# A change to a kernel

A Trainium2 kernel in raw Bass. Each change is traced through the code before it is run; then its result is given, and at the end why.

## The inputs

The reference program's inputs, by name, type and shape:

~~~text
x: float32 [4, 512, 512]
ctx_1024: float32 [4, 512, 256]
L0_xattn_Wq: float32 [128, 256]
L0_xattn_bq: float32 [128]
L0_xattn_Wk: float32 [128, 256]
L0_xattn_bk: float32 [128]
L0_ffn_gate_w: float32 [2048, 512]
L0_ffn_up_w: float32 [2048, 512]
L0_ffn_down_w: float32 [512, 2048]
~~~

## The kernel

This version passes the check below. Parts that the changes do not touch are left out, as marked.

~~~python
from contextlib import ExitStack, contextmanager
import concourse.bass as bass
from concourse import mybir
F32 = mybir.dt.float32
BF16 = mybir.dt.bfloat16
F16 = mybir.dt.float16
I32 = mybir.dt.int32
ALU = mybir.AluOpType
ACT = mybir.ActivationFunctionType
AX = mybir.AxisListType
P = 128
BLOCK = 32
# ... lines 13 to 16 left out
MAGIC_FLOOR = 1.5 * 2 ** 14
# ... lines 18 to 22 left out
def xattn_ffn(nc, x, ctxT, wqT, bq, wkT, bk, gate_w, up_w, down_w, ident, out):
    B, L, H = x.shape
    C = ctxT.shape[1]
    I = gate_w.shape[0]
    LT = L // P
    HT = H // P
    CT = C // P
    IT = I // P
    CH = I // 512
    RT = B * LT
    UNIT = 2048
    GROUPS = UNIT // 512
    RING = LT
    assert L == H == 512 and C % P == 0 and CH == B and HT == B and IT == 4 * GROUPS and RT > 2 * RING
# ... lines 37 to 42 left out
    x1_dram = nc.dram_tensor("x1_dram", (RT, P, H), F32, kind="Internal").ap()
    with ExitStack() as stack:
        def sb(name, shape, dt):
            return stack.enter_context(nc.sbuf_tensor(name, shape, dt))
        def bank(name):
            return stack.enter_context(nc.psum_tensor(name, [P, 512], F32))
        def sem(name):
            return stack.enter_context(nc.semaphore(name))
        gu_hi = sb("gu_hi", [P, HT, 2, CH, 512], F16)
        gu_lo = sb("gu_lo", [P, HT, 2, CH, 512], F16)
        dn_hi = sb("dn_hi", [P, IT, H], F16)
        dn_lo = sb("dn_lo", [P, IT, H], F16)
        X = sb("X", [P, LT, H], F32)
        h = sb("h", [P, RING, UNIT], F32)
        W = [sb(f"W{k}", [P, UNIT], F32) for k in range(3)]
        absW = sb("absW", [P, UNIT], BF16)
# ... lines 59 to 66 stand in the diff
        bq_sb = sb("bq_sb", [P, 1], F32)
# ... lines 68 to 73 stand in the diff
        rscale = sb("rscale", [P, NB], F32)
        dscale = sb("dscale", [P, NB], F32)
        smax = sb("smax", [P, 3], F32)
        umax = sb("umax", [P, 3], F32)
        pow2 = sb("pow2", [P, 1], F32)
        rpow2 = sb("rpow2", [P, 1], F32)
        unscale = sb("unscale", [P, 3, 4], F32)
        now_unscale = sb("now_unscale", [P, 2], F32)
        stats = sb("stats", [P, LT, 6], F32)
        mv = sb("mv", [P, LT, 2], F32)
        veps = sb("veps", [P, LT], F32)
        rstd = sb("rstd", [P, LT], F32)
        nmean = sb("nmean", [P, LT], F32)
        nmr = sb("nmr", [P, LT], F32)
        mhalf = sb("mhalf", [P, LT], F32)
        pool_idle = sb("pool_idle", [P, 4], F32)
        dve_idle = sb("dve_idle", [P, 1], F32)
        nmax = sb("nmax", [P, LT], F32)
        esum = sb("esum", [P, LT], F32)
        rsum = sb("rsum", [P, LT], F32)
# ... lines 94 to 100 stand in the diff
        hpow2 = sb("hpow2", [P, 1], F32)
        hrpow2 = sb("hrpow2", [P, 1], F32)
        odown = sb("odown", [P, 1 + RING, HT], F32)
        ctx_sb = R1
        XT = R1
        qT, kT = R2[:, 0, :], R2[:, 1, :]
# ... lines 107 to 114 stand in the diff
        G = [bank(f"G{i}") for i in range(4)]
        TB = [bank(f"TB{i}") for i in range(2)]
        AB = [bank(f"AB{i}") for i in range(2)]
        consts_in = sem("consts_in")
        x_in = sem("x_in")
        ctx_in = sem("ctx_in")
        w_in = [sem(f"w_in{k}") for k in range(3)]
        x1_written = sem("x1_written")
# ... lines 123 to 127 left out
        const_ready = sem("const_ready")
# ... lines 129 to 138 left out
        xm_taken = sem("xm_taken")
# ... lines 140 to 149 left out
        turned = sem("turned")
        hi_ready = sem("hi_ready")
        rest_ready = sem("rest_ready")
        lo_ready = sem("lo_ready")
        xs_ready = sem("xs_ready")
        xr_ready = sem("xr_ready")
        xnorm_ready = sem("xnorm_ready")
        xv_ready = sem("xv_ready")
        xabs_ready = sem("xabs_ready")
# ... lines 159 to 166 stand in the diff
        silu_ready = sem("silu_ready")
        h_ready = sem("h_ready")
# ... lines 169 to 174 stand in the diff
            def __init__(self, s):
                self.s, self.base, self.n, self.turn, self.each = s, 0, 0, 0, 0
            def done(self, instruction):
                instruction.then_inc(self.s, 1)
                self.n += 1
            @property
            def value(self):
                return self.turn * self.each + (self.base + self.n)
            def enter(self, turn, each):
                self.base, self.n, self.turn, self.each = self.base + self.n, 0, turn, each
            def leave(self, turns):
                assert self.n == self.each, (self.n, self.each)
                self.base, self.n, self.turn, self.each = self.base + turns * self.each, 0, 0, 0
        ROWS0 = 2
        def unit(b, k):
            return (0, 1, 3)[k] if isinstance(b, int) and b == 0 else 3 * b + (k + 1)
        UNITS = 3 * B + 1
        def rows0_half(half):
            return (rows0[:, half * UNIT // 2:(half + 1) * UNIT // 2], slice(half * NB // 2, (half + 1) * NB // 2))
        def group(u, g):
            return g % 2, 4 * u + g
        def unit_part(gu, dn, k, g, b):
            if k < 2:
                return gu[:, g, k, b, :]
            return dn[:, 4 * g:4 * g + 4, bass.ds(b * P, P)]
        FIRST, LAST = RING, RT - 1
        def run_slots(slot, fori):
            slot(FIRST, result=False)
            with fori(FIRST + 1, LAST) as r:
                slot(r)
# ... lines 205 to 211 stand in the diff
            return odown[:, j - TAIL + 1 if isinstance(j, int) and j >= TAIL else 0, :]
        block = stack.enter_context(nc.Block())
        @block.sync
        def _(sp):
            def load_unit(b, k):
                rows = (gate_rows, up_rows, down_rows)[k]
                dst = W[k][:, :] if k == 2 else W[k][:, :].rearrange("p (t n) -> p t n", n=H)
                sp.dma_start(dst, rows[b]).then_inc(w_in[k], 16)
            def store_rows(b):
                sp.wait_ge(xm_taken, LT * b + LT)
                sp.dma_start(x1_dram[bass.ds(b * LT, LT)].rearrange("t p h -> p t h"), X[:, :, :]).then_inc(x1_written, 16)
            def loads(b):
                sp.wait_ge(turned, group(unit(b - 1, 0), 4)[1])
                load_unit(b, 0)
                sp.wait_ge(xm_ready, LT * b)
                sp.dma_start(ctx_sb[:, :, :], ctx_cols[b]).then_inc(ctx_in, 16)
                store_rows(b - 1)
                sp.wait_ge(turned, group(unit(b - 1, 1), 4)[1])
                load_unit(b, 1)
                sp.wait_ge(x1_written, 16 * b)
                if isinstance(b, int):
                    sp.wait_ge(rows0_ready, LT)
                sp.dma_start(X[:, :, :], x_rows[b]).then_inc(x_in, 16)
                sp.wait_ge(turned, group(unit(b - 1, 2), 4)[1])
# ... lines 236 to 238 left out
            for dst, src in ((wq_sb[:, :, :], wqT.rearrange("(t p) d -> p t d", p=P)),
                             (wk_sb[:, :, :], wkT.rearrange("(t p) d -> p t d", p=P)),
                             (bq_sb[:, :], bq), (bk_sb[:, :], bk), (idf[:, :], ident)):
                sp.dma_start(dst, src).then_inc(consts_in, 16)
            sp.dma_start(X[:, :, :], x_rows[0]).then_inc(x_in, 16)
# ... lines 244 to 248 left out
            sp.wait_ge(turned, group(unit(B - 1, 0), 4)[1])
            sp.dma_start(row_in, x1_dram[FIRST]).then_inc(row_loaded, 16)
# ... lines 251 to 261 left out
            def next_row(r):
                sp.wait_ge(xnorm_ready, r - FIRST)
                load_row(r)
            next_row(FIRST + 1)
            with sp.Fori(FIRST + 2, RT) as r:
                next_row(r)
                store_out(r - (FIRST + 2))
                load_residual(r - (FIRST + 1))
            with sp.Fori(RT - FIRST - 2, RT - 1) as j:
                store_out(j)
                load_residual(j + 1)
            store_out(RT - 1)
        @block.gpsimd
        def _(pool):
            own = Steps(pool_step)
            def carry_wait(n):
                nc.gpsimd.tensor_tensor(pool_idle[:, n:n + 1], mhalf[:, 0:1], mhalf[:, 0:1], ALU.mult)
            def inverse_std(m, n, ready):
# ... lines 280 to 284 left out
                nc.gpsimd.tensor_tensor(nmr[:, 0:n], nmean[:, 0:n], rstd[:, 0:n], ALU.mult).then_inc(ready, 1)
            def unit_max(b, k):
                pool.wait_ge(smax_ready, 3 * b + (k + 1))
                carry_wait(1 + k)
                nc.gpsimd.partition_all_reduce(umax[:, k:k + 1], smax[:, k:k + 1], P,
                                               bass.bass_isa.ReduceOp.max).then_inc(umax_ready, 1)
# ... lines 291 to 299 left out
            with pool.Fori(1, B) as b:
# ... lines 301 to 303 left out
                carry_wait(0)
# ... lines 305 to 308 left out
            with pool.Fori(0, RT - FIRST) as n:
                own.enter(n, 3)
                pool.wait_ge(xs_ready, n + 1)
                carry_wait(0)
# ... lines 313 to 315 left out
        def _(pe):
            def turn4(dst, tiles):
                for j, t in enumerate(tiles):
                    last = pe.matmul(dst[:, j * P:(j + 1) * P], t, idf[:, :], is_transpose=True,
                                     start=(j == 0), stop=(j == 3))
                return last
            def turn_group(u, g, tiles):
                which, n = group(u, g)
                if not isinstance(n, int) or n >= 2:
                    pe.wait_ge(lo_ready, n - 1)
                turn4(TB[which], tiles).then_inc(turned, 1)
            def subtract_hi(u, g, hi):
                which, n = group(u, g)
                pe.wait_ge(hi_ready, n + 1)
                pe.matmul(TB[which][:, :], neg_id[:, :], hi, start=False, stop=True,
                          skip_group_check=True).then_inc(rest_ready, 1)
            def half_products(n, g, tile, chunk):
                dst = G[2 * n[0] + g]
                m = 0
                for j in range(HT):
                    for a, w in ((xT_hi, gu_hi), (xT_hi, gu_lo), (xT_lo, gu_hi)):
                        last = pe.matmul(dst[:, :], a[:, tile, j * P:(j + 1) * P], w[:, j, g, chunk, :],
                                         start=(m == 0), stop=(m == 3 * HT - 1))
                        m += 1
                last.then_inc((gate_ready, up_ready)[g], 1)
            def turn_unit(b, k):
                u = unit(b, k)
                pe.wait_ge(wd_ready, u + 1)
                for pair in range(GROUPS // 2):
                    for g in (2 * pair, 2 * pair + 1):
                        if k < 2:
                            tiles = [W[k][:, t * H + g * P:t * H + (g + 1) * P] for t in range(4)]
                        else:
                            tiles = [W[k][:, (4 * g + t) * P:(4 * g + t + 1) * P] for t in range(4)]
# ... lines 350 to 354 left out
            def turn(b, attention=True, products=True):
                taken = 14 * b
                nothing = iter(())
                def half(r, g):
                    if products:
                        if r == 0 and g == 0:
                            pe.wait_ge(lo_ready, group(3 * b - 1, 4)[1])
                        if g == 0:
                            pe.wait_ge(h_ready, LT * b + (r - LT + 1))
# ... lines 364 to 367 left out
                def project(i):
                    w = (wq_sb, wk_sb)[i]
                    pe.wait_ge(ctx_in, 16 * b + 16)
                    if not isinstance(b, int):
                        pe.wait_ge(xm_taken, LT * b + (i - 1))
                    for t in range(CT):
                        last = pe.matmul(AB[i][:, :], w[:, t, :], ctx_sb[:, t, :], start=(t == 0), stop=(t == CT - 1))
                    last.then_inc(att_ready, 1)
# ... lines 376 to 379 left out
                def turn_probs(nt):
                    pe.wait_ge(att_taken, taken + (nt + 7))
                    pe.wait_ge(probs_ready, LT * b + (nt + 1))
                    turn4(AB[nt % 2], [probs[:, nt, j * P:(j + 1) * P] for j in range(HT)]).then_inc(att_ready, 1)
                def turn_rows(lt):
                    if lt < 2:
                        pe.wait_ge(att_taken, taken + (lt + 5))
                    else:
                        pe.wait_ge(xm_taken, LT * b + (lt - 1))
                    pe.wait_ge(xn_ready, LT * b + (lt + 1))
                    turn4(AB[lt % 2], [xn[:, lt % 2, j * P:(j + 1) * P] for j in range(HT)]).then_inc(att_ready, 1)
                def attend_rows(lt, tiles=range(HT)):
                    if tiles[0] == 0:
                        pe.wait_ge(att_taken, taken + max(lt + 11, 12))
                    for j in tiles:
                        last = pe.matmul(AB[lt % 2][:, :], XT[:, lt % 2, j * P:(j + 1) * P], AT[:, j, :],
                                         start=(j == 0), stop=(j == HT - 1))
                    if tiles[-1] == HT - 1:
                        last.then_inc(xm_ready, 1)
                down = turn_unit(b - 1, 2) if products else nothing
                gate, up = (turn_unit(b, 0), turn_unit(b, 1)) if attention else (nothing, nothing)
# ... lines 401 to 407 left out
                next(down, None)
                half(1, 1)
                next(down, None)
# ... lines 411 to 413 left out
                next(down, None)
                attend(turn_rows, 0)
                attend(turn_rows, 1)
                next(down, None)
# ... lines 418 to 420 left out
                if products:
# ... lines 422 to 424 left out
                if products:
# ... lines 426 to 432 left out
                if not products:
                    next(gate)
                if not attention:
                    pe.wait_ge(xm_taken, RT)
                    turn_row(FIRST)
                half(3, 0)
                if products:
                    next(up, None)
                attend(attend_rows, 2)
                if products:
                    next(up, None)
                attend(attend_rows, 3, range(HT // 2))
                if products:
                    next(up, None)
# ... lines 447 to 460 stand in the diff
                for t in (2 * pair, 2 * pair + 1):
                    turn_group(ROWS0, t, [rows0[:, t * H + j * P:t * H + (j + 1) * P] for j in range(HT)])
                for t in (2 * pair, 2 * pair + 1):
# ... lines 464 to 491 stand in the diff
                def products(c):
# ... lines 493 to 542 stand in the diff
                act.wait_ge(ready, count)
                nc.scalar.activation(dst, src, func, **kw).then_inc(signal, 1)
            def split_unit(u, dst, as_tiles=False, at_once=2):
                for first in range(0, GROUPS, at_once):
                    for part, ready, signal in ((0, turned, hi_ready), (1, rest_ready, lo_ready)):
                        for g in range(first, first + at_once):
                            which, n = group(u, g)
                            src = TB[which][:, :]
                            if as_tiles:
                                src = src.rearrange("p (j n) -> p j n", n=P)
                            take(dst(part, g), src, ready, n + 1, signal)
                        yield
            def split_weight(b, k):
                return split_unit(unit(b, k), lambda part, g: unit_part(*((gu_hi, dn_hi), (gu_lo, dn_lo))[part], k, g, b),
                                  as_tiles=(k == 2))
            def unit_abs(u, v):
                if not isinstance(u, int) or u > 0:
# ... lines 560 to 566 left out
            def turn(b, attention=True, products=True):
                nothing = iter(())
                def silu_tile(r):
                    if products:
                        if r == 0:
                            act.wait_ge(unscale_ready, b)
                        silu_of(LT * b + (r - LT), r % 2, now_unscale[:, 0:1])
                def attend(step, *args):
                    if attention:
                        step(*args)
                def take_projection(i):
                    take((qT, kT)[i], AB[i][:, :], att_ready, 10 * b + (i + 1), att_taken,
                         func=ACT.Identity, bias=(bq_sb, bk_sb)[i][:, 0:1])
                def exponentials(nt):
                    act.wait_ge(nmax_ready, LT * b + (nt + 1))
                    nc.scalar.activation(probs[:, nt, :], AB[nt % 2][:, :], ACT.Exp, bias=nmax[:, nt:nt + 1],
                                         accum_out=esum[:, nt:nt + 1]).then_inc(att_taken, 1)
                def take_probs(nt):
                    take(AT[:, :, nt * P:(nt + 1) * P], AB[nt % 2][:, :].rearrange("p (j n) -> p j n", n=P),
                         att_ready, 10 * b + (nt + 5), att_taken)
                def normalize(lt):
                    if lt == 0:
                        act.wait_ge(rstd_ready, b + 1 if isinstance(b, int) and b == 0 else b + 2)
                    nc.scalar.activation(xn[:, lt % 2, :], X[:, lt, :], ACT.Identity,
                                         scale=rstd[:, lt:lt + 1], bias=nmr[:, lt:lt + 1]).then_inc(xn_ready, 1)
                def take_rows(lt):
                    take(XT[:, lt % 2, :], AB[lt % 2][:, :], att_ready, 10 * b + (lt + (3 if lt < 2 else 7)), att_taken)
                down = split_weight(b - 1, 2) if products else nothing
                gate, up = (split_weight(b, 0), split_weight(b, 1)) if attention else (nothing, nothing)
                def abs_of(k):
                    if attention:
                        unit_abs(unit(b, k), W[k][:, :])
                if not attention:
                    silu_tile(0)
                    normalize_row(FIRST)
# ... lines 602 to 613 stand in the diff
                attend(take_projection, 0)
                attend(take_projection, 1)
                abs_of(0)
                next(down, None)
                attend(exponentials, 0)
                attend(exponentials, 1)
                next(down, None)
# ... lines 621 to 624 left out
                next(down, None)
                attend(take_rows, 0)
                attend(take_rows, 1)
                next(down, None)
                attend(take_probs, 0)
                attend(take_probs, 1)
                if products:
# ... lines 632 to 634 left out
                if products:
# ... lines 636 to 642 left out
                if products:
# ... lines 644 to 649 left out
                if products:
# ... lines 651 to 663 left out
                for _ in up:
                    pass
            def normalize_rows0():
                act.wait_ge(rstd_ready, 2)
                for lt in range(LT):
                    nc.scalar.activation(rows0[:, lt * H:(lt + 1) * H], X[:, lt, :], ACT.Identity,
                                         scale=rstd[:, lt:lt + 1], bias=nmr[:, lt:lt + 1]).then_inc(rows0_ready, 1)
            def rows0_absolutes(half):
                ready, count, done = ((rows0_v, 1, rows0_abs), (wv_ready, ROWS0 + 1, wabs_ready))[half]
                act.wait_ge(wabs_used, ROWS0)
                act.wait_ge(ready, count)
# ... lines 675 to 678 left out
            turn(0, products=False)
            rows0_absolutes(1)
            for _ in split_unit(ROWS0, lambda part, t: (xT_hi, xT_lo)[part][:, t, :]):
                pass
            unit_abs(unit(0, 2), W[2][:, :])
            with act.Fori(1, B) as b:
                turn(b)
            def normalize_row(r):
                act.wait_ge(xr_ready, r - (FIRST - 1))
                nc.scalar.activation(xw, row_in, ACT.Identity,
                                     scale=rstd[:, 0:1], bias=nmr[:, 0:1]).then_inc(xnorm_ready, 1)
# ... lines 690 to 731 stand in the diff
            def carry_wait():
                dve.tensor_copy(dve_idle[:, :], bq_sb[:, :])
            def then(instruction):
                own.done(instruction)
                dve.wait_ge(dve_step, own.value)
# ... lines 737 to 740 left out
            def block_scales(src, am, sc):
                then(dve.tensor_reduce(am, blocks(src), AX.X, ALU.max, apply_absolute_value=True))
                then(dve.tensor_scalar(sc, am, 1.0 / FP8_MAX, TINY, ALU.mult, ALU.max))
# ... lines 744 to 746 left out
            def round_e4m3(v, av, read=None):
                then(dve.scalar_tensor_tensor(v, av, MAGIC_FLOOR, v, ALU.max, ALU.add))
                last = dve.scalar_tensor_tensor(v, av, MAGIC_FLOOR, v, ALU.max, ALU.subtract)
                if read is None:
                    then(last)
                else:
                    last.then_inc(read[0], 1)
                    dve.wait_ge(*read)
            def row_stats(n):
                for lt in range(LT):
                    last = dve.bn_stats(stats[:, lt, :], X[:, lt, :])
                then(last)
                if not isinstance(n, int):
                    carry_wait()
                for lt in range(LT):
                    last = dve.bn_aggr(mv[:, lt, :], stats[:, lt, :])
                last.then_inc(stats_ready, 1)
            def unit_scale(b, k):
                dve.wait_ge(w_in[k], 16 * b + 16)
                then(dve.tensor_reduce(amax[:, :], blocks(W[k][:, :]), AX.X, ALU.max, apply_absolute_value=True))
                yield
                then(dve.tensor_scalar(scale[:, k, :], amax[:, :], 1.0 / FP8_MAX, TINY, ALU.mult, ALU.max))
                dve.tensor_reduce(smax[:, k:k + 1], scale[:, k, :], AX.X, ALU.max).then_inc(smax_ready, 1)
                then(dve.reciprocal(rscale[:, :], scale[:, k, :]))
                dve.tensor_tensor(blocks(W[k][:, :]), blocks(W[k][:, :]), each_block(rscale[:, :]),
                                  ALU.mult).then_inc(wv_ready, 1)
                yield
            def unit_round(b, k):
# ... lines 775 to 777 left out
                dve.tensor_scalar(unscale[:, k, bass.ds(b, 1)], pow2[:, :], 1.0 / ROOM,
# ... lines 779 to 782 left out
                round_e4m3(W[k][:, :], absW[:, :], (wabs_used, u + 1))
                yield
                dve.tensor_tensor(blocks(W[k][:, :]), blocks(W[k][:, :]), each_block(dscale[:, :]),
                                  ALU.mult).then_inc(wd_ready, 1)
                yield
            def all_of(steps):
                for _ in steps:
                    pass
            def hidden_of(n, pair, dst, factor):
                dve.wait_ge(silu_ready, n + 1)
# ... lines 793 to 798 stand in the diff
                        hidden_of(LT * b + (r - LT), r % 2, h[:, r, bass.ds((b - 1) * 512, 512)], now_unscale[:, 1:2])
                def add_attention(lt):
                    dve.wait_ge(xm_ready, LT * b + (lt + 1))
                    dve.tensor_tensor(X[:, lt, :], X[:, lt, :], AB[lt % 2][:, :], ALU.add).then_inc(xm_taken, 1)
                def row_max(nt):
                    dve.wait_ge(energy_ready, LT * b + (nt + 1))
                    dve.tensor_reduce(nmax[:, nt:nt + 1], AB[nt % 2][:, :], AX.X, ALU.max, negate=True).then_inc(nmax_ready, 1)
                def divide_rows():
                    dve.wait_ge(att_taken, 14 * b + 6)
                    then(dve.reciprocal(rsum[:, :], esum[:, :]))
# ... lines 809 to 823 stand in the diff
                        pass
                    hidden_tile(3)
                    return
                all_of(unit_scale(b, 0))
                gate = unit_round(b, 0)
                if products:
# ... lines 830 to 835 left out
                if products:
# ... lines 837 to 839 left out
                    up = unit_scale(b, 1)
# ... lines 841 to 844 left out
                    down = unit_scale(b, 2)
                    next(down)
                    next(up)
                    add_attention(0)
                    hidden_tile(1)
                    hidden_tile(2)
                    add_attention(1)
                    next(up)
                    next(down)
                    down = unit_round(b, 2)
                    next(down)
                    add_attention(2)
# ... lines 857 to 872 stand in the diff
                    add_attention(3)
# ... lines 874 to 887 stand in the diff
            for half, (abs_ready, count, done) in enumerate(((rows0_abs, 1, rows0_d), (wabs_ready, ROWS0 + 1, wd_ready))):
                rows, cols = rows0_half(half)
                dve.wait_ge(abs_ready, count)
                round_e4m3(rows, absW[:, half * UNIT // 2:(half + 1) * UNIT // 2],
# ... lines 892 to 898 stand in the diff
                turn(b)
                own.leave(B - 1)
            def stats_of_row(r):
                dve.wait_ge(row_loaded, 16 * (r - (FIRST - 1)))
                then(dve.bn_stats(xstats[:, :], row_in))
                if not isinstance(r, int):
                    carry_wait()
# ... lines 906 to 912 stand in the diff
            def round_row(r):
# ... lines 914 to 920 stand in the diff
                yield
                then(dve.tensor_scalar(scale[:, 0, :], amax[:, :], 1.0 / FP8_MAX, TINY, ALU.mult, ALU.max))
                then(dve.tensor_reduce(smax[:, 0:1], scale[:, 0, :], AX.X, ALU.max))
# ... lines 924 to 931 stand in the diff
                hw = hidden_rows(j)
                dve.wait_ge(habs_ready, j + 1)
                round_e4m3(hw, absW[:, :])
                then(dve.tensor_scalar(odown_of(j), unscale[:, 2, :], hpow2[:, 0:1], 1.0 / ROOM, ALU.mult, ALU.mult))
                dve.tensor_tensor(blocks(hw), blocks(hw), each_block(dscale[:, :]), ALU.mult).then_inc(hd_ready, 1)
            def result_of(j):
                dve.wait_ge(residual_loaded, 16 * j + 16)
                dve.wait_ge(down_ready, j + 1)
                for n in range(HT):
                    cols = slice(n * P, (n + 1) * P)
                    last = dve.scalar_tensor_tensor(row_out[:, cols], down_bank(j)[:, cols], odown_of(j)[:, n:n + 1],
                                                    row_out[:, cols], ALU.mult, ALU.add)
                last.then_inc(down_taken, 1)
            turn(B, attention=False)
            def slot(r, result=True, last=False):
                def chunk(c):
                    hidden_of(4 * r + c, c % 2, h[:, r % RING, c * 512:(c + 1) * 512], unscale[:, 1, c:c + 1])
                if result:
                    result_of(r - (RING + 1))
                    dve.wait_ge(down_taken, r - RING)
                round_hidden(r - RING)
# ... lines 953 to 971 stand in the diff
                    own.enter(r - first, SLOT_STEPS)
# ... lines 973 to 990 stand in the diff
    import numpy as np
    import concourse.bacc as bacc
    from concourse.bass_utils import run_bass_kernel_spmd
    arrays = {
        "x": np.ascontiguousarray(x),
# ... lines 996 to 1012 left out
~~~

## The check

Each version is built for the chip and then run in the instruction-level simulator with its race detector on. The run must end, and the outputs must be finite and agree with the reference within bounds. A version can fail by a data race, a semaphore race, a deadlock, NaN or inf, wrong values, a read of memory that it has not written, or a refusal by the build. The simulator fills memory that was never written with NaN and refuses most reads of bytes that still belong to an earlier tile.

## Change 1, to the kernel above

~~~diff
--- before.py
+++ after.py
@@ -59,8 +59,7 @@
         AT = sb("AT", [P, HT, 512], F32)
         R1 = sb("R1", [P, 2, 512], F32)
         R2 = sb("R2", [P, 2, 512], F32)
-        xT_hi = sb("xT_hi", [P, RING + 1, 512], F16)
-        xT_lo = sb("xT_lo", [P, RING + 1, 512], F16)
+        xT = sb("xT", [P, 2, RING + 1, 512], F16)
         silu = sb("silu", [P, 2, 512], F32)
         wq_sb = sb("wq_sb", [P, CT, P], F32)
         wk_sb = sb("wk_sb", [P, CT, P], F32)
@@ -68,6 +67,7 @@
         bk_sb = sb("bk_sb", [P, 1], F32)
         idf = sb("idf", [P, P], F32)
         neg_id = sb("neg_id", [P, P], F16)
+        idh = sb("idh", [P, P], F16)
         NB = UNIT // BLOCK
         amax = sb("amax", [P, NB], F32)
         scale = sb("scale", [P, 3, NB], F32)
@@ -94,7 +94,7 @@
         xstats = sb("xstats", [P, 6], F32)
         xmv = sb("xmv", [P, 2], F32)
         XB = H // BLOCK
-        xamax = sb("xamax", [P, XB], F32)
+        xamax = sb("xamax", [P, NB], F32)
         xscale = sb("xscale", [P, NB], F32)
         xrscale = sb("xrscale", [P, XB], F32)
         xdscale = sb("xdscale", [P, XB], F32)
@@ -107,8 +107,9 @@
         xn = R2
         probs = h[:, :, 3 * 512:]
         rows0 = h[:, 0, :]
-        hT_hi = AT[:, 0:2, :].bitcast(F16).rearrange("p a n -> p (a n)")
-        hT_lo = AT[:, 2:4, :].bitcast(F16).rearrange("p a n -> p (a n)")
+        hT = AT[:, :, :].bitcast(F16).rearrange("p g (a n) -> p g a n", a=2)
+        x_parts = X[:, 0, :].bitcast(F16).rearrange("p (a n) -> p a n", a=2)
+        xT_hi, xT_lo = xT[:, 0, :, :], xT[:, 1, :, :]
         xw = R2[:, 0, :]
         absX = R1[:, 0, :].bitcast(BF16)[:, 0:512]
         row_in, row_out = W[0][:, 0:H], X[:, 1, :]
@@ -159,8 +160,8 @@
         xd_ready = sem("xd_ready")
         x_turned = sem("x_turned")
         xhi_ready = sem("xhi_ready")
-        xrest_ready = sem("xrest_ready")
         xlo_ready = sem("xlo_ready")
+        xT_ready = sem("xT_ready")
         gate_ready = sem("gate_ready")
         unscale_ready = sem("unscale_ready")
         up_ready = sem("up_ready")
@@ -169,6 +170,8 @@
         hv_ready = sem("hv_ready")
         habs_ready = sem("habs_ready")
         hd_ready = sem("hd_ready")
+        hhi_ready = sem("hhi_ready")
+        hlo_ready = sem("hlo_ready")
         down_ready = sem("down_ready")
         down_taken = sem("down_taken")
         class Steps:
@@ -205,7 +208,10 @@
             slot(LAST, last=True)
         TAIL = RT - RING
         def hidden_rows(j):
-            return W[(2, 0, 1, 2)[j - TAIL] if isinstance(j, int) and j >= TAIL else 1][:, :]
+            return W[0 if isinstance(j, int) and j == TAIL else 1][:, :]
+        def hidden_parts(j):
+            which = 0 if isinstance(j, int) and j > TAIL and (j - TAIL) % 2 else 2
+            return W[which][:, :].bitcast(F16).rearrange("p (a n) -> p a n", a=2)
         def down_bank(j):
             return AB[(j - TAIL + 1) % 2 if isinstance(j, int) and j >= TAIL else 0]
         def odown_of(j):
@@ -447,14 +453,12 @@
                 attend(attend_rows, 3, range(HT // 2, HT))
                 if products:
                     next(up, None)
-                if not attention:
-                    subtract_row_hi(FIRST)
                 half(3, 1)
                 for part in (gate, up):
                     for _ in part:
                         pass
             pe.wait_ge(consts_in, 80)
-            pe.wait_ge(const_ready, 1)
+            pe.wait_ge(const_ready, 2)
             turn(0, products=False)
             for pair, (done, count) in enumerate(((rows0_d, 1), (wd_ready, ROWS0 + 1))):
                 pe.wait_ge(done, count)
@@ -464,28 +468,29 @@
                     subtract_hi(ROWS0, t, xT_hi[:, t, :])
             with pe.Fori(1, B) as b:
                 turn(b)
+            def turn_parts(bank, parts, tiles):
+                for a in range(2):
+                    for j, t in enumerate(tiles):
+                        c = (4 * a + j) * P
+                        last = pe.matmul(bank[:, :].bitcast(F16)[:, c:c + P], parts[:, a, t * P:(t + 1) * P], idh[:, :],
+                                         is_transpose=True, start=(c == 0), stop=(c == 7 * P))
+                return last
             def turn_row(r):
-                pe.wait_ge(xd_ready, r - (FIRST - 1))
-                turn4(AB[1], [xw[:, j * P:(j + 1) * P] for j in range(HT)]).then_inc(x_turned, 1)
-            def subtract_row_hi(r):
-                pe.wait_ge(xhi_ready, r - (FIRST - 1))
-                pe.matmul(AB[1][:, :], neg_id[:, :], xT_hi[:, RING, :], start=False, stop=True,
-                          skip_group_check=True).then_inc(xrest_ready, 1)
+                pe.wait_ge(xlo_ready, r - (FIRST - 1))
+                turn_parts(AB[1], x_parts, range(HT)).then_inc(x_turned, 1)
             turn(B, attention=False)
             def turn_hidden(j, g):
-                hw = hidden_rows(j)
-                turn_group(j + UNITS, g, [hw[:, (4 * g + t) * P:(4 * g + t + 1) * P] for t in range(4)])
-            def rest(j, g):
-                subtract_hi(j + UNITS, g, hT_hi[:, g * 512:(g + 1) * 512])
-            def down_part(j, g, part):
-                if part == 1:
-                    pe.wait_ge(lo_ready, group(j + UNITS, g)[1] + 1)
+                which, n = group(j + UNITS, g)
+                pe.wait_ge(lo_ready, n - 1)
+                turn_parts(TB[which], hidden_parts(j), range(4 * g, 4 * g + 4)).then_inc(turned, 1)
+            def down_group(j, g):
+                pe.wait_ge(lo_ready, group(j + UNITS, g)[1] + 1)
                 for k in range(4 * g, 4 * g + 4):
-                    for a, w in ((((hT_hi, dn_hi), (hT_hi, dn_lo)), ((hT_lo, dn_hi),))[part]):
-                        last = pe.matmul(down_bank(j)[:, :], a[:, k * P:(k + 1) * P], w[:, k, :],
-                                         start=(g == 0 and part == 0 and k == 0 and w is dn_hi),
-                                         stop=(g == 3 and part == 1 and k == IT - 1))
-                if g == 3 and part == 1:
+                    cols = slice((k - 4 * g) * P, (k - 4 * g + 1) * P)
+                    for a, w in ((0, dn_hi), (0, dn_lo), (1, dn_hi)):
+                        last = pe.matmul(down_bank(j)[:, :], hT[:, g, a, cols], w[:, k, :],
+                                         start=(k == 0 and a == 0 and w is dn_hi), stop=(k == IT - 1 and a == 1))
+                if g == 3:
                     last.then_inc(down_ready, 1)
             def slot(r, result=True, last=False):
                 j = r - RING
@@ -493,50 +498,36 @@
                     pe.wait_ge(h_ready, 4 * r + (c + 1))
                     half_products((c % 2,), 0, RING, c)
                     half_products((c % 2,), 1, RING, c)
-                def down(g):
-                    down_part(j, g, 0)
-                    down_part(j, g, 1)
-                pe.wait_ge(xlo_ready, r - (FIRST - 1))
+                pe.wait_ge(xT_ready, r - (FIRST - 1))
                 for c in range(3):
                     products(c)
-                pe.wait_ge(hd_ready, r - (RING - 1))
+                pe.wait_ge(hlo_ready, r - (RING - 1))
                 turn_hidden(j, 0)
                 turn_hidden(j, 1)
                 products(3)
-                rest(j, 0)
-                rest(j, 1)
                 if not last:
                     turn_row(r + 1)
                 if result:
                     pe.wait_ge(down_taken, r - RING)
-                down(0)
+                down_group(j, 0)
                 turn_hidden(j, 2)
+                down_group(j, 1)
                 turn_hidden(j, 3)
-                if not last:
-                    subtract_row_hi(r + 1)
-                down(1)
-                rest(j, 2)
-                rest(j, 3)
-                down(2)
-                down(3)
+                down_group(j, 2)
+                down_group(j, 3)
             run_slots(slot, pe.Fori)
             groups = [(j, g) for j in range(TAIL, RT) for g in range(GROUPS)]
+            def turn_next(j, g):
+                if g == 0:
+                    pe.wait_ge(hlo_ready, j + 1)
+                turn_hidden(j, g)
+            turn_next(*groups[0])
             for n, (j, g) in enumerate(groups):
-                if n == 0:
-                    pe.wait_ge(hd_ready, j + 1)
-                    turn_hidden(j, g)
-                    rest(j, g)
+                if n + 1 < len(groups):
+                    turn_next(*groups[n + 1])
                 if g == 0 and j > TAIL:
                     pe.wait_ge(down_taken, j - 1)
-                down_part(j, g, 0)
-                if n + 1 < len(groups):
-                    following = groups[n + 1]
-                    if following[1] == 0:
-                        pe.wait_ge(hd_ready, following[0] + 1)
-                    turn_hidden(*following)
-                down_part(j, g, 1)
-                if n + 1 < len(groups):
-                    rest(*following)
+                down_group(j, g)
         @block.scalar
         def _(act):
             def take(dst, src, ready, count, signal, func=ACT.Copy, **kw):
@@ -602,12 +593,12 @@
                     next(down)
                     row_abs(FIRST)
                     next(down)
+                    row_hi(FIRST)
                     silu_tile(1)
                     next(down)
                     next(down)
                     silu_tile(2)
-                    take_row(FIRST, 0)
-                    take_row(FIRST, 1)
+                    take_row(FIRST)
                     silu_tile(3)
                     return
                 silu_tile(0)
@@ -690,42 +681,62 @@
             def row_abs(r):
                 act.wait_ge(xv_ready, r - (FIRST - 1))
                 nc.scalar.activation(absX, xw, ACT.Abs, scale=MAGIC).then_inc(xabs_ready, 1)
-            def take_row(r, part):
-                dst, ready, signal = ((xT_hi, x_turned, xhi_ready), (xT_lo, xrest_ready, xlo_ready))[part]
-                take(dst[:, RING, :], AB[1][:, :], ready, r - (FIRST - 1), signal)
+            def row_hi(r):
+                act.wait_ge(xd_ready, r - (FIRST - 1))
+                nc.scalar.activation(x_parts[:, 0, :], xw, ACT.Copy).then_inc(xhi_ready, 1)
+            def take_row(r):
+                take(xT[:, :, RING, :], AB[1][:, :].bitcast(F16).rearrange("p (a n) -> p a n", a=2),
+                     x_turned, r - (FIRST - 1), xT_ready)
             turn(B, attention=False)
             def hidden_abs(j):
                 act.wait_ge(hv_ready, j + 1)
                 nc.scalar.activation(absW[:, :], hidden_rows(j), ACT.Abs, scale=MAGIC).then_inc(habs_ready, 1)
-            def split_hidden(j, each=False):
-                return split_unit(j + UNITS, lambda part, g: (hT_hi, hT_lo)[part][:, g * 512:(g + 1) * 512],
-                                  at_once=1 if each else 2)
+            def hidden_hi(j, turned_before):
+                act.wait_ge(hd_ready, j + 1)
+                act.wait_ge(turned, 4 * turned_before + 4 * (UNITS + 1))
+                nc.scalar.activation(hidden_parts(j)[:, 0, :], hidden_rows(j), ACT.Copy).then_inc(hhi_ready, 1)
+            def take_hidden(j, g):
+                which, n = group(j + UNITS, g)
+                take(hT[:, g, :, :], TB[which][:, :].bitcast(F16).rearrange("p (a n) -> p a n", a=2),
+                     turned, n + 1, lo_ready)
             def slot(r, result=True, last=False):
-                hidden_abs(r - RING)
-                split = split_hidden(r - RING)
+                j = r - RING
+                hidden_abs(j)
                 silu_of(4 * r, 0, unscale[:, 0, 0:1])
+                hidden_hi(j, j - 1)
                 silu_of(4 * r + 1, 1, unscale[:, 0, 1:2])
-                if not last:
-                    normalize_row(r + 1)
                 if last:
                     hidden_abs(TAIL)
+                else:
+                    normalize_row(r + 1)
                 silu_of(4 * r + 2, 0, unscale[:, 0, 2:3])
-                next(split)
+                take_hidden(j, 0)
+                take_hidden(j, 1)
                 if not last:
                     row_abs(r + 1)
+                    row_hi(r + 1)
                 silu_of(4 * r + 3, 1, unscale[:, 0, 3:4])
-                next(split)
                 if not last:
-                    take_row(r + 1, 0)
-                next(split)
-                if not last:
-                    take_row(r + 1, 1)
-                next(split)
+                    take_row(r + 1)
+                take_hidden(j, 2)
+                take_hidden(j, 3)
             run_slots(slot, act.Fori)
-            for j in range(TAIL, RT):
-                for step, _ in enumerate(split_hidden(j, each=True)):
-                    if step == (0, 2, 2, -1)[j - TAIL]:
-                        hidden_abs(j + 1)
+            hidden_hi(TAIL, TAIL - 1)
+            take_hidden(TAIL, 0)
+            hidden_abs(TAIL + 1)
+            take_hidden(TAIL, 1)
+            take_hidden(TAIL, 2)
+            hidden_hi(TAIL + 1, TAIL - 1)
+            take_hidden(TAIL, 3)
+            for j in range(TAIL + 1, RT):
+                take_hidden(j, 0)
+                if j + 1 < RT:
+                    hidden_abs(j + 1)
+                take_hidden(j, 1)
+                take_hidden(j, 2)
+                if j + 1 < RT:
+                    hidden_hi(j + 1, j - 1)
+                take_hidden(j, 3)
         @block.vector
         def _(dve):
             own = Steps(dve_step)
@@ -793,6 +804,10 @@
                 dve.wait_ge(up_ready, n + 1)
                 dve.scalar_tensor_tensor(dst, G[2 * pair + 1][:, :], factor, silu[:, pair, :],
                                          ALU.mult, ALU.mult).then_inc(h_ready, 1)
+            def keep_unscale(b):
+                dve.wait_ge(h_ready, LT * b + 2)
+                dve.tensor_copy(now_unscale[:, :], unscale[:, 0:2, bass.ds(b, 1)]).then_inc(unscale_ready, 1)
+                dve.wait_ge(unscale_ready, b + 1)
             def turn(b, attention=True, products=True):
                 def hidden_tile(r):
                     if products:
@@ -809,15 +824,12 @@
                     for nt in range(LT):
                         dve.tensor_scalar(probs[:, nt, :], probs[:, nt, :], rsum[:, nt:nt + 1], None,
                                           ALU.mult).then_inc(probs_ready, 1)
-                if products:
-                    dve.wait_ge(h_ready, LT * b + (2 - LT))
-                    dve.tensor_copy(now_unscale[:, :], unscale[:, 0:2, bass.ds(b - 1, 1)]).then_inc(unscale_ready, 1)
-                    dve.wait_ge(unscale_ready, b)
                 if not attention:
                     stats_of_row(FIRST)
                     hidden_tile(0)
                     scale_row(FIRST)
                     round_row(FIRST)
+                    row_lo(FIRST)
                     hidden_tile(1)
                     hidden_tile(2)
                     for _ in scale_hidden(0):
@@ -857,16 +869,19 @@
                     add_attention(3)
                     next(down)
                     hidden_tile(3)
+                    keep_unscale(b)
                 else:
+                    down = unit_scale(b, 2)
                     for nt in range(LT):
                         row_max(nt)
                     divide_rows()
                     all_of(gate)
-                    add_attention(0)
                     up = unit_scale(b, 1)
                     next(up)
+                    add_attention(0)
                     add_attention(1)
                     next(up)
+                    next(down)
                     up = unit_round(b, 1)
                     next(up)
                     add_attention(2)
@@ -874,14 +889,16 @@
                     dve.wait_ge(xm_taken, LT)
                     row_stats(0)
                     next(up)
+                    return down
             dve.wait_ge(consts_in, 80)
             dve.tensor_scalar(neg_id[:, :], idf[:, :], -1.0, None, ALU.mult).then_inc(const_ready, 1)
+            dve.tensor_copy(idh[:, :], idf[:, :]).then_inc(const_ready, 1)
             dve.sem_inc(h_ready, 2)
-            turn(0, products=False)
+            down = turn(0, products=False)
             for half, ready in enumerate((rows0_v, wv_ready)):
                 dve.wait_ge(rows0_ready, 2 * half + 2)
                 rows, cols = rows0_half(half)
-                block_scales(rows, amax[:, cols], xscale[:, cols])
+                block_scales(rows, xamax[:, cols], xscale[:, cols])
                 dve.tensor_scalar(dscale[:, cols], xscale[:, cols], -X_SCALE, None, ALU.mult)
                 then(dve.reciprocal(rscale[:, cols], xscale[:, cols]))
                 dve.tensor_tensor(blocks(rows), blocks(rows), each_block(rscale[:, cols]), ALU.mult).then_inc(ready, 1)
@@ -892,7 +909,8 @@
                            (wabs_used, ROWS0 + 1) if half else None)
                 dve.tensor_tensor(blocks(rows), blocks(rows), each_block(dscale[:, cols]), ALU.mult).then_inc(done, 1)
             dve.wait_ge(wd_ready, ROWS0 + 1)
-            all_of(unit_scale(0, 2))
+            keep_unscale(0)
+            next(down)
             all_of(unit_round(0, 2))
             with dve.Fori(1, B) as b:
                 own.enter(b - 1, TURN_STEPS)
@@ -906,7 +924,7 @@
                 dve.bn_aggr(xmv[:, :], xstats[:, :]).then_inc(xs_ready, 1)
             def scale_row(r):
                 dve.wait_ge(xnorm_ready, r - (FIRST - 1))
-                block_scales(xw, xamax[:, :], xscale[:, 0:XB])
+                block_scales(xw, xamax[:, 0:XB], xscale[:, 0:XB])
                 dve.tensor_scalar(xdscale[:, :], xscale[:, 0:XB], -X_SCALE, None, ALU.mult)
                 then(dve.reciprocal(xrscale[:, :], xscale[:, 0:XB]))
                 dve.tensor_tensor(blocks(xw), blocks(xw), each_block(xrscale[:, :]), ALU.mult).then_inc(xv_ready, 1)
@@ -914,7 +932,14 @@
                 dve.wait_ge(xabs_ready, r - (FIRST - 1))
                 round_e4m3(xw, absX)
                 dve.tensor_tensor(blocks(xw), blocks(xw), each_block(xdscale[:, :]), ALU.mult).then_inc(xd_ready, 1)
-            def scale_hidden(j, turned_before=None):
+            def row_lo(r):
+                dve.wait_ge(xhi_ready, r - (FIRST - 1))
+                dve.tensor_tensor(x_parts[:, 1, :], xw, x_parts[:, 0, :], ALU.subtract).then_inc(xlo_ready, 1)
+            def hidden_lo(j):
+                dve.wait_ge(hhi_ready, j + 1)
+                parts = hidden_parts(j)
+                dve.tensor_tensor(parts[:, 1, :], hidden_rows(j), parts[:, 0, :], ALU.subtract).then_inc(hlo_ready, 1)
+            def scale_hidden(j):
                 rows = h[:, j % RING, :]
                 hw = hidden_rows(j)
                 then(dve.tensor_reduce(amax[:, :], blocks(rows), AX.X, ALU.max, apply_absolute_value=True))
@@ -924,8 +949,8 @@
                 power_of_two(hpow2[:, :], hrpow2[:, :], smax[:, 0:1])
                 dve.tensor_scalar(dscale[:, :], scale[:, 0, :], hrpow2[:, 0:1], -ROOM, ALU.mult, ALU.mult)
                 then(dve.reciprocal(rscale[:, :], scale[:, 0, :]))
-                if turned_before is not None:
-                    dve.wait_ge(turned, 4 * turned_before + 4 * (UNITS + 1))
+                if not isinstance(j, int) or j not in (0, TAIL):
+                    dve.wait_ge(hlo_ready, j)
                 dve.tensor_tensor(blocks(hw), blocks(rows), each_block(rscale[:, :]), ALU.mult).then_inc(hv_ready, 1)
                 yield
             def round_hidden(j):
@@ -953,19 +978,22 @@
                 if not last:
                     stats_of_row(r + 1)
                 chunk(0)
+                hidden_lo(r - RING)
                 chunk(1)
                 if last:
                     all_of(scale_hidden(TAIL))
                     round_hidden(TAIL)
                     chunk(2)
+                    hidden_lo(TAIL)
                     all_of(scale_hidden(TAIL + 1))
                     chunk(3)
                 else:
                     scale_row(r + 1)
                     chunk(2)
                     round_row(r + 1)
+                    row_lo(r + 1)
                     chunk(3)
-                    all_of(scale_hidden(r - (RING - 1), turned_before=r - RING))
+                    all_of(scale_hidden(r - (RING - 1)))
             @contextmanager
             def fori(first, end):
                 with dve.Fori(first, end) as r:
@@ -973,18 +1001,21 @@
                     yield r
                     own.leave(end - first)
             run_slots(slot, fori)
-            scale_14 = scale_hidden(TAIL + 2, turned_before=TAIL - 1)
-            next(scale_14)
+            first = scale_hidden(TAIL + 2)
+            next(first)
             round_hidden(TAIL + 1)
             result_of(TAIL - 1)
-            next(scale_14)
-            scale_15 = scale_hidden(TAIL + 3, turned_before=TAIL)
-            next(scale_15)
+            hidden_lo(TAIL + 1)
+            next(first)
+            second = scale_hidden(TAIL + 3)
+            next(second)
             result_of(TAIL)
             round_hidden(TAIL + 2)
-            next(scale_15)
             result_of(TAIL + 1)
+            hidden_lo(TAIL + 2)
+            next(second)
             round_hidden(TAIL + 3)
+            hidden_lo(TAIL + 3)
             result_of(TAIL + 2)
             result_of(TAIL + 3)
 def kernel(x, ctx_1024, L0_xattn_Wq, L0_xattn_bq, L0_xattn_Wk, L0_xattn_bk, L0_ffn_gate_w, L0_ffn_up_w, L0_ffn_down_w):
~~~

### Trace

1. The diff in order:
- xT joins xT_hi and xT_lo in one F16 tensor; idh is new; xamax grows from XB to NB columns.
- hT re-views AT as [P,4,2,512]. x_parts is a new F16 view of X[:,0,:].
- Semaphores: xrest_ready goes; xT_ready, hhi_ready and hlo_ready come.
- hidden_rows uses W[0] or W[1]; hidden_parts uses W[2] or W[0].
- PE: const_ready reaches 2; F16 transposes of both parts go into AB[1] and TB; down_group replaces down_part and rest.
- ACT: row_hi, take_row, hidden_hi and take_hidden; new slot and tail order.
- DVE: keep_unscale; W[2]'s scale starts inside turn(0); row_lo and hidden_lo; hlo_ready replaces the turned wait in scale_hidden.

2. Space. xT and hT are neutral. idh adds 256 bytes and xamax adds 192 bytes, so growth is 448 bytes per partition. That is small, and the three new views add nothing.

3. Constants. DVE increments const_ready once for neg_id and once for idh, and PE waits for 2. The idh copy reads idf after consts_in reaches 80. This closes.

4. Does keep_unscale count right? The initial increment makes h_ready 2. keep_unscale(0) waits for 2 and raises unscale_ready to 1; ACT in turn(1) needs 1. At the end of turn(1), h_ready is 6 and the wait is 4*1+2 = 6; unscale_ready becomes 2. turn(3) leaves 4, which turn(4) needs. All four silu reads of now_unscale precede the fourth h_ready increment, so the overwrite is ordered.

5. Does early W[2] scaling clobber amax? In turn(0) the second `next(up)` reads amax inside a `then(...)`. `next(down)` overwrites it afterwards. The rows0 scales now use xamax, so amax holds W[2]'s maxima until the second `next(down)`. wv_ready order stays rows0 = 3, then W[2] = 4. This closes.

6. F16 transposes. Eight outputs of 128 F16 values are 8*256 = 2048 bytes, one bank. Each has unit step, even length and a 4-byte aligned start, the form in which the Trainium skill's PSUM page says every element of a 2-byte transpose lands at its own address. ACT reads the bank as F16, and reads may have any dtype. idh matches the input dtype.

7. TB and hT reuse. turn_hidden waits `lo_ready, n - 1`, so group n-2 has been taken from the same TB. take_hidden(j,g) overwrites hT[:,g] after `turned, n + 1`. PE issued that transpose after down_group(j-1,g), and PE matmuls complete in program order as the TensorE page states. down_group then waits for lo_ready n+1. In the tail only one group is turned ahead, so the same waits serve.

8. W buffers, first trip. hidden_parts(0) is W[2]. hidden_hi(0,-1) waits `turned >= 4*UNITS`, so all weight units have been turned. For a middle j, the wait is for the turns of j-1, so W[2] is free. scale_hidden(j) rewrites W[1] after hlo_ready j, which follows hidden_hi and hidden_lo of j-1.

9. W buffers, tail (TAIL = 12). Rows 12 use W[0] with parts W[2]; rows 13 use W[1] with parts W[0]. hidden_hi(13) waits for hd_ready 14, which DVE reaches after hidden_lo(12) has read W[0]. Row 14 uses W[1] after hlo_ready 14, and its parts W[2] after the turns of row 12. Row 15's parts W[0] wait for the turns of row 13. These close.

10. Progress in slot 4. DVE row_lo(5) needs ACT row_hi(5), which needs xd_ready from round_row(5). ACT first takes hidden groups 0 and 1, turned by PE after hlo_ready 1. PE's turn_row(5) comes after products(3); DVE emits row_lo(5) before chunk(3). ACT's fourth silu precedes take_row(5). No cycle appears. In turn(B), PE's turn_row(FIRST) precedes half(3,0), and ACT's take_row precedes silu_tile(3), which is consistent.

11. Who owns X[:,0,:] when x_parts is first written? The final batch leaves X to be stored by `sp.dma_start(x1_dram[...], X[:, :, :]).then_inc(x1_written, 16)` in store_rows(3). In-loop calls are store_rows(b-1), so b = 3 stores only batch 2. The batch-3 store must come after the loop. Lines 251 to 261 are left out. Could it sit ahead of line 250 instead? Lines 244 to 248 lie between the x_rows[0] load and the row_in load; what they hold is not printed, though they must at least carry the loop over loads, and probably the remaining first loads. Even an early store would have to have read X before x_parts is first written.

12. The chain to the first write is printed. `sp.dma_start(row_in, x1_dram[FIRST])` follows only the printed wait on turned for unit (3,0). Row 4 belongs to batch 1, whose store was already awaited within loads, so this load needs nothing of the batch-3 store. row_loaded 16 lets DVE compute stats; pool follows on xs_ready; ACT normalizes row 4 into R2; DVE scales and rounds it and raises xd_ready to 1. ACT then runs `act.wait_ge(xd_ready, 1)` and writes `x_parts[:, 0, :]`, the first half of X[:,0,:]. DVE row_lo writes the other half after xhi_ready.

13. Does any other link carry x1_written 64 to ACT or DVE? Up to row_hi(FIRST), ACT's turn(B) waits on unscale_ready, turned, rest_ready, gate_ready, xr_ready, xv_ready and xd_ready. DVE's waits before row_lo are row_loaded, up_ready, silu_ready, xnorm_ready and xabs_ready. PE waits for `xm_taken, RT`, which shows that the additions are finished, not that the DMA has read X. residual_loaded would carry such an order, since row_out is X[:,1,:] loaded by SP, but the first result_of comes in slot 5, after both writes. Previously X[:,0,:] was not written in this phase.

14. So the DMA's read of X[:,0,:] and ACT's F16 write have no ordering in the printed lines. The DMA page makes the completion semaphore the author's only evidence that a DMA is done. That is a data race at the first row_hi. Later x_parts writes have their own chain: row_hi(5) follows x_turned for row 4 through ACT's take_row(4).

15. AB[1] at the boundary: PE waits for xm_taken 16 before turn_row(4). The last slot turns no row, so AB[1] is free for row 12's sum. This closes.

16. Ranking: the one fault found is the unordered reuse of X[:,0,:] against the final x1 store. Counts, banks and W rotation hold. The reserve is that an unseen SP line before the row_in load might await that store. The forecast is a data race.

Verdict before the run: it fails with a data race (chance of passing: 19 in 100).

### Result

The version failed with a data race.

~~~text
RaceCondition: Single-core race (core 0)
WRITE(X) without proper synchronization with prior op READ(X) that updates x1_written to 64, but this WRITE only waited on x1_written >= 48. The prior op is SDMA packets on HWDGE queue of SP (qSPDynamicHW) engines 0,1,2,3,4,5,6,7,8,9,10,11,12,13,14,15 (#29 on engine 0).
Prior Instruction I-139 :  SP DMACopy wait:S[xm_taken]>=16 out=[dt.float32@x1_dram_set+786432:[[512, 128], [65536, 4], [1, 512]]] in=[dt.float32@X_set:[[2048, 128], [512, 4], [1, 512]]] queue=qSPDynamicHW mode=Copy oob_is_err=True cce_op=AluOpType.bypass single_packet=False ant_dge_precooked=True  update:S[x1_written]+=16
Current Instruction I-2520 : ACT Activation wait:S[xd_ready]>=1 out=[dt.float16@X_set:[[4096, 128], [1, 512]]] in=[dt.float32@R2_set:[[1024, 128], [1, 512]], 0, 1, 0] func=ActivationFunctionType.Copy  update:S[xhi_ready]++1
~~~

## Trying a fix

Steps 11 to 14 found it: I-139 stores batch 3 and raises x1_written to 64; I-2520 is row_hi(FIRST), ordered only after 48. It must wait for 16 * B. Separately, result_of(TAIL + 1) before hidden_lo(TAIL + 2) deadlocks with PE's turn_next(14, 0).

~~~diff
--- before.py
+++ after.py
@@ -594,4 +594,5 @@
                     row_abs(FIRST)
                     next(down)
+                    act.wait_ge(x1_written, 16 * B)
                     row_hi(FIRST)
                     silu_tile(1)
@@ -1012,6 +1013,6 @@
             result_of(TAIL)
             round_hidden(TAIL + 2)
+            hidden_lo(TAIL + 2)
             result_of(TAIL + 1)
-            hidden_lo(TAIL + 2)
             next(second)
             round_hidden(TAIL + 3)
~~~

ACT now waits for 64, and xhi_ready carries that to DVE's row_lo. The store was already issued, so a new deadlock is unlikely. In the tail, down_ready 14 needs down_group(13, 3), which PE issues after hlo_ready 15; the swap supplies it first. hidden_hi(14) needs only row 12's turns and hd_ready 15. Space and step counts stay. An unseen hazard later in the slots is the remaining risk. Chance of passing: 80 in 100.

The patched version passed the check.

The run confirms that the two hunks together pass; no run tested either alone, and the patched version was not run on a chip. The patch cures the race. ACT gives up overlapping `row_hi(FIRST)` with the store; the wait could also stand in DVE before `round_row(FIRST)`, since `xd_ready` carries it. "The store was already issued" rests on left-out SP lines, since no printed line places the last store. "needs only row 12's turns" is false of the order: ACT issues `hidden_hi(14, 12)` after `take_hidden(13, 2)`.

## Why change 1 failed

The deciding rule is in the Trainium skill's DMA page: only the full completion count shows that a DMA has finished. Before the change nothing wrote `X[:, 0, :]` after the last store, so that part of `X` needed no such wait. A chip has the same unordered pair, so a late store could write F16 parts as row 12's residual. How often is not run.

The tail needs a second rule: what PE awaits for the group turned ahead must not come, on DVE, after a wait for the product that PE issues next. Before the change PE awaited `hd_ready` there, which `round_hidden(TAIL + 2)` raised ahead of `result_of(TAIL + 1)`.

The trace in hindsight. The forecast was right. Steps 11 to 14 decided it. Steps 11 and 16 kept a doubt about left-out SP lines; the message settles it with "only waited on x1_written >= 48".

The trace missed a second fault. Step 10 tested progress only in slot 4 and in `turn(B)`, and step 7 looked in the tail at buffer reuse, so the row boundary from 13 to 14 was not followed across PE and DVE. That cycle follows from the printed order; no run showed the deadlock itself, as the race came first and the patched version changed both places.

To carry over. When scratch is moved onto a buffer that an earlier phase stores by DMA, check that the first new writer is ordered after the full completion count of the last store. When an engine turns one group ahead, check the tail waits at every row boundary for a cycle.
